# A change to a kernel

A Trainium2 kernel in raw Bass. Each change is traced through the code before it is run; then its result is given, and at the end why.

## The inputs

From the reference program:

~~~python
kernel_name = 'mk_adaln_attn_ffn_d2_seqx_r4_9a3875'
~~~

The reference program's inputs, by name, type and shape:

~~~text
x: float32 [4, 512, 256]
cond_1024: float32 [4, 256]
L0_cond_w_q: float32 [256, 256]
L0_cond_b_q: float32 [256]
L0_cond_w_k: float32 [256, 256]
L0_cond_b_k: float32 [256]
L0_cond_w_v: float32 [256, 256]
L0_cond_b_v: float32 [256]
L0_cond_w_o: float32 [256, 256]
L0_cond_b_o: float32 [256]
L0_cond_w_f1: float32 [256, 1024]
L0_cond_b_f1: float32 [1024]
L0_cond_w_f2: float32 [1024, 256]
L0_cond_b_f2: float32 [256]
L0_cond_w_ada: float32 [256, 1536]
L0_cond_b_ada: float32 [1536]
L0_attn_q1_w: float32 [256, 256]
L0_attn_q2_w: float32 [256, 256]
L0_attn_k1_w: float32 [256, 256]
L0_attn_k2_w: float32 [256, 256]
L0_attn_v_w: float32 [512, 256]
L0_attn_c_w: float32 [256, 512]
L0_attn_subln_w: float32 [32]
L0_attn_lq1: float32 [16]
L0_attn_lk1: float32 [16]
L0_attn_lq2: float32 [16]
L0_attn_lk2: float32 [16]
L0_attn_bn_gamma: float32 [256]
L0_attn_bn_beta: float32 [256]
L0_cond2_base_layer: float32 [256, 256]
L0_cond2_w1: float32 [256, 256]
L0_cond2_b1: float32 [256]
L0_cond2_w2: float32 [256, 4096]
L0_cond2_b2: float32 [4096]
L0_cond2_ln_g: float32 [256]
L0_cond2_ln_b: float32 [256]
L0_ffn_gate_w: float32 [8, 256]
L0_ffn_W1: float32 [8, 256, 1024]
L0_ffn_b1: float32 [8, 1024]
L0_ffn_W2: float32 [8, 1024, 256]
L0_ffn_b2: float32 [8, 256]
L0_ffn_sW1: float32 [256, 1024]
L0_ffn_sb1: float32 [1024]
L0_ffn_sW2: float32 [1024, 256]
L0_ffn_sb2: float32 [256]
L1_cond_W_f: float32 [256, 256]
L1_cond_b_f: float32 [256]
L1_cond_W_i: float32 [256, 256]
L1_cond_b_i: float32 [256]
L1_cond_W_h: float32 [256, 256]
L1_cond_b_h: float32 [256]
L1_attn_Wqkv: float32 [768, 256]
L1_attn_bqkv: float32 [768]
L1_attn_Wout: float32 [256, 256]
L1_attn_bout: float32 [256]
L1_attn_proj: float32 [16, 16, 64]
L1_cond2_W_z: float32 [256, 256]
L1_cond2_U_z: float32 [256, 256]
L1_cond2_C_z: float32 [256, 256]
L1_cond2_b_z: float32 [256]
L1_cond2_W_r: float32 [256, 256]
L1_cond2_U_r: float32 [256, 256]
L1_cond2_C_r: float32 [256, 256]
L1_cond2_b_r: float32 [256]
L1_cond2_W: float32 [256, 256]
L1_cond2_U: float32 [256, 256]
L1_cond2_C: float32 [256, 256]
L1_cond2_b: float32 [256]
L1_ffn_W_in: float32 [2040, 256]
L1_ffn_b_in: float32 [2040]
L1_ffn_W_out: float32 [256, 2040]
~~~

## The kernel

This version passes the check below. Parts that the changes do not touch are left out, as marked.

~~~python
import math
from contextlib import ExitStack
import numpy as np
import concourse.bass as bass
from concourse import mybir
F32 = mybir.dt.float32
F16 = mybir.dt.float16
BF16 = mybir.dt.bfloat16
U32 = mybir.dt.uint32
ALU = mybir.AluOpType
ACT = mybir.ActivationFunctionType
X_AXIS = mybir.AxisListType.X
P = 128
B, T, D = 4, 512, 256
TOK = B * T
DC = D // P
# ... lines 17 to 27 left out
class Steps:
    def __init__(self, eng, sem):
        self.eng, self.sem, self.n = eng, sem, 0
    def __call__(self, ins):
        self.n += 1
        ins.then_inc(self.sem, 1)
        self.eng.wait_ge(self.sem, self.n)
class Asks:
    def __init__(self, eng, out, back):
        self.eng, self.out, self.back, self.n = eng, out, back, 0
# ... lines 38 to 43 left out
    def call(self):
        self.n += 1
        self.eng.sem_inc(self.out, 1)
    def hear(self):
        self.eng.wait_ge(self.back, self.n)
class Answers:
    def __init__(self, eng, asked, back):
        self.eng, self.asked, self.back, self.n = eng, asked, back, 0
    def __call__(self, out, in_, func, **kw):
        self.hear()
        self.tell(self.eng.activation(out, in_, func, **kw))
    def hear(self):
        self.n += 1
        self.eng.wait_ge(self.asked, self.n)
    def tell(self, ins):
        ins.then_inc(self.back, 1)
    def call(self):
        self.eng.sem_inc(self.back, 1)
class Phase:
# ... lines 63 to 78 left out
    def sb(self, name, shape, dt=F32):
        return self.ctx.enter_context(self.nc.sbuf_tensor(f"{self.tag}_{name}", shape, dt))
    def ps(self, name, shape, dt=F32):
        return self.ctx.enter_context(self.nc.psum_tensor(f"{self.tag}_{name}", shape, dt))
    def rejoin(self):
        self.nc.all_engine_barrier(sems_to_clear=range(self.held[0].num, self.held[-1].num + 1))
class EarlyWeights:
    def __init__(self, nc, ctx, tag, loaded):
        self.nc, self.ctx, self.tag, self.loaded = nc, ctx, tag, loaded
    def sb(self, name, shape):
        return self.ctx.enter_context(self.nc.sbuf_tensor(f"{self.tag}_{name}", shape, F32))
def make_constants(nc, ctx):
    ident = ctx.enter_context(nc.sbuf_tensor("ident", [P, P], F32))
    ones = ctx.enter_context(nc.sbuf_tensor("ones", [P, P], F32))
    with ExitStack() as inner:
        ph = Phase(nc, inner, "const")
        (ph.zeroed,) = ph.semaphores("zeroed")
# ... lines 96 to 121 left out
NT = TOK // P
# ... lines 123 to 149 left out
        last = v.scalar_tensor_tensor(out=y[:, t, :], in0=x[:, t, :], scalar=mv[:, t, 0:1], in1=scale1,
                                      op0=ALU.subtract, op1=ALU.mult)
    step(last)
    for t in tiles:
        last = v.scalar_tensor_tensor(out=y[:, t, :], in0=y[:, t, :], scalar=cols.alpha[:, t:t + 1], in1=shift,
                                      op0=ALU.mult, op1=ALU.add)
# ... lines 156 to 159 left out
        last = act.activation(junk[:, t % TT, :], y[:, t, :], ACT.Square, accum_out=cols.y2[:, t:t + 1])
# ... lines 161 to 167 left out
        last = v.scalar_tensor_tensor(out=junk[:, t % TT, :], in0=x[:, t, :], scalar=1.0, in1=y[:, t, :], op0=ALU.mult,
                                      op1=ALU.mult, accum_out=cols.xz[:, t:t + 1])
# ... lines 170 to 189 left out
        last = v.tensor_scalar(x[:, t, :], x[:, t, :], cols.ca[:, t:t + 1], None, ALU.mult)
    step(last)
    for t in tiles:
        last = v.scalar_tensor_tensor(out=x[:, t, :], in0=y[:, t, :], scalar=cols.cb[:, t:t + 1], in1=x[:, t, :],
                                      op0=ALU.mult, op1=ALU.add)
    return last
def hyperbolic_block(nc, K, io, spare, xcT):
    ident, ones = K
    with ExitStack() as ctx:
        ph = Phase(nc, ctx, "hyp")
        (ph.x0_loaded, ph.x1_loaded, ph.x2_loaded, ph.x3_loaded, ph.cond_loaded, ph.qkv_loaded, ph.weights, ph.late_loaded,
         ph.dve_step, ph.act_step, ph.asked, ph.answered, ph.selected, ph.ada_done, ph.ada_moved, ph.y_ready,
         ph.turned, ph.turn_read, ph.qkv_done, ph.qkv_read, ph.squared, ph.sq_read, ph.scaled, ph.heads_turned, ph.heads_read,
         ph.filled, ph.scores_ready, ph.probs_ready, ph.values_done, ph.out_ready, ph.out_copied, ph.out_turned, ph.out_read,
         ph.o_ready, ph.tok_done, ph.tok_read, ph.h_done, ph.h_read, ph.norms_done, ph.norms_moved, ph.limits_done,
         ph.moved) = ph.semaphores(
# ... lines 206 to 208 left out
            "filled", "scores_ready", "probs_ready", "values_done", "out_ready", "out_copied", "out_turned", "out_read",
            "o_ready", "tok_done", "tok_read", "h_done", "h_read", "norms_done", "norms_moved", "limits_done",
            "moved")
        ph.x_loaded = (ph.x0_loaded, ph.x1_loaded, ph.x2_loaded, ph.x3_loaded)
# ... lines 213 to 235 left out
def hyp_project(nc, ph, io, K, x, y, ada, cols, mv, bn, junk, qk, v, loose, late):
    ident, ones = K
    wo, wf1, bo, bf1, bf2 = late
    QKV = 3 * D
    with ExitStack() as inner:
        def sb(name, shape):
            return inner.enter_context(nc.sbuf_tensor("hyp_" + name, shape, F32))
# ... lines 243 to 268 left out
        with nc.Block() as block:
# ... lines 270 to 341 left out
            def _(act):
# ... lines 343 to 348 left out
                for b in range(B):
                    act.wait_ge(ph.ada_done, b + 2)
                    act.copy(ada[:, b, :, :].rearrange("p k d -> p (k d)"), ada_ps(b).rearrange("p a n -> p (a n)")
                             ).then_inc(ph.ada_moved, 1)
                def move(b):
                    act.wait_ge(ph.turned, b + 1)
                    act.copy(aT[:, :, :], aT_ps).then_inc(ph.turn_read, 1)
# ... lines 356 to 366 left out
                def move_heads(b):
                    for k in range(2):
                        for hg in range(HG):
                            act.wait_ge(ph.heads_turned, 2 * HG * b + HG * k + hg + 1)
                            act.copy(qk[:, b, k, hg, :], heads_ps(b, k, hg)).then_inc(ph.heads_read, 1)
# ... lines 372 to 469 left out
def hyp_attend(nc, ph, ident, qk, v, o, norms, work, oT):
    UNITS = B * HG * TT
    SLOTS, RING = 3, 4
    with ExitStack() as inner:
# ... lines 474 to 478 left out
        with nc.Block() as block:
            @block.tensor
            def _(pe):
# ... lines 482 to 502 left out
                def turn(n):
                    pe.wait_ge(ph.out_copied, n + 1)
                    if n >= 1:
                        pe.wait_ge(ph.out_read, n)
# ... lines 507 to 527 left out
            def _(dve):
                step = Steps(dve, ph.dve_step)
                for n in range(B * HG):
# ... lines 531 to 540 left out
                    dve.tensor_tensor(to, four[:, :, :, 0:HD], rsum[:, :, :].unsqueeze(3).to_broadcast([P, TT, 4, HD]), ALU.mult
                                      ).then_inc(ph.out_read, 1)
                    dve.wait_ge(ph.out_read, n + 1)
                    if hg == HG - 1:
                        mine = o[:, TT * b:TT * b + TT, :].rearrange("p t (h d) -> p t h d", d=HD)
                        dve.tensor_tensor(work, mine, mine, ALU.mult).then_inc(ph.o_ready, 1)
                        dve.wait_ge(ph.o_ready, 2 * b + 1)
                        dve.tensor_reduce(norms[:, TT * b:TT * b + TT, :], work, X_AXIS, ALU.add).then_inc(ph.o_ready, 1)
                        dve.wait_ge(ph.o_ready, 2 * b + 2)
        ph.rejoin()
def hyp_finish(nc, ph, io, K, wo, bo, wf1, bf1, bf2, ada, x, y, cols, lanes, mv, bn, head_norms, junk, xcT):
    ident, ones = K
    HRING = 3
    WO_BANKS = (2, 4, 6, 0)
    with ExitStack() as inner:
        def sb(name, shape):
            return inner.enter_context(nc.sbuf_tensor("hyp_" + name, shape, F32))
# ... lines 558 to 572 left out
        with nc.Block() as block:
# ... lines 574 to 641 left out
            def _(act):
# ... lines 643 to 645 left out
                for b in range(B):
# ... lines 647 to 649 left out
                    act.copy(aT[:, b % 2, :, :], turn_ps).then_inc(ph.turn_read, 1)
# ... lines 651 to 659 left out
                def turn_out(b):
                    act.wait_ge(ph.turned, B + b + 1 if b < 3 else B + b + 2)
                    act.copy(aT[:, b % 2, :, :], turn_ps).then_inc(ph.turn_read, 1)
# ... lines 663 to 668 left out
                def move_sums(b):
                    act.wait_ge(ph.norms_done, b + 1)
                    act.copy(sums[:, :], norm_ps).then_inc(ph.norms_moved, 1)
# ... lines 672 to 811 left out
    ident, ones = K
    with ExitStack() as ctx:
        ph = Phase(nc, ctx, "diff")
# ... lines 815 to 900 left out
def diff_stream(nc, ph, ident, ones, one, eps, affine, weigh, wqk, wv, wc, sub, mx, blank, nowhere, slots, xcT, x1T):
    with ExitStack() as inner:
        sb = lambda name, shape: inner.enter_context(nc.sbuf_tensor(f"diff_{name}", shape, F32))
# ... lines 904 to 932 left out
        with nc.Block() as block:
# ... lines 934 to 1054 left out
            def _(act):
# ... lines 1056 to 1061 left out
                for i in range(-AHEAD, ITEMS + 7):
                    done_batch, rel = finished(i)
                    for s in range(STEPS):
# ... lines 1065 to 1074 left out
                        if s == 0 and i + AHEAD < ITEMS:
                            act.wait_ge(ph.proj_ready, 2 * (i + AHEAD) + 1)
                            act.copy(qk[:, (i + AHEAD) % (AHEAD + 1), 0, :], mix[:, :]).then_inc(ph.proj_taken, 1)
# ... lines 1078 to 1092 left out
                        if v_tiles(i, s):
                            b, t = v_tiles(i, s)
                            act.wait_ge(ph.v_ready, TT * b + t + 1)
                            act.copy(v[:, b % 2, t, :, :], mix[:, :].rearrange("p (h d) -> p h d", d=VD)).then_inc(ph.v_taken, 1)
                        if s == 4 and 0 <= i - 1 < ITEMS:
                            act.wait_ge(ph.summed, i)
                            act.copy(sumT[:, :], mix[:, :]).then_inc(ph.sums_taken, 1)
                        if done_batch is not None and 2 <= rel <= 5 and s == 3:
                            k = rel - 2
                            act.wait_ge(ph.y_turned, 4 * done_batch + k + 1)
                            act.copy(yT[:, k, :], mix[:, :]).then_inc(ph.y_taken, 1)
# ... lines 1104 to 1185 left out
R = 8
E = 8
NT = TOK // P
# ... lines 1189 to 1200 left out
class ExpertWeights:
# ... lines 1202 to 1211 left out
    def load_small(self, eng, io, loaded):
        eng.dma_start(self.wg[:, :, :], io["L0_ffn_gate_w_T"].rearrange("(c p) n -> p c n", p=P)).then_inc(loaded, 16)
        eng.dma_start(self.lows[:, 0, 0:FC], io["L0_ffn_sb1_T"]).then_inc(loaded, 16)
        eng.dma_start(self.lows[:, 1:E, 0:FC], io["L0_ffn_b1_T"][1:E, :, :].rearrange("e p c -> p e c")).then_inc(loaded, 16)
        eng.dma_start(self.lows[:, E, 0:FC], io["L0_ffn_b1_T"][0, :, :]).then_inc(loaded, 16)
    def load(self, eng, io, x, loaded):
# ... lines 1218 to 1221 left out
        eng.dma_start(self.raw(x)[:, 0, :].rearrange("p (c n) -> p c n", c=DC), one.rearrange("(c p) n -> p c n", p=P)
                      ).then_inc(loaded, 16)
        eng.dma_start(self.raw(x)[:, 1, :].rearrange("p (m n) -> p m n", m=FC), two.rearrange("(m p) n -> p m n", p=P)
                      ).then_inc(loaded, 16)
def low_rank_layer(nc, K, io, scratch, experts, x1T, x2T):
    ident, ones = K
    with ExitStack() as ctx:
        ph = Phase(nc, ctx, "lora")
# ... lines 1230 to 1236 left out
        ph.weights_loaded = in_flight.semaphores(*(f"weights_loaded_{x}" for x in range(EARLY)))
# ... lines 1238 to 1413 left out
    ident, ones = K
    with ExitStack() as ctx:
        ph = Phase(nc, ctx, "moe")
# ... lines 1417 to 1428 left out
        ph.weights_loaded, ph.tile_loaded = dict(zip(range(EARLY, E + 1), flags)), flags[E + 1 - EARLY:]
# ... lines 1430 to 1432 left out
def expert_stream(nc, ph, in_flight, io, ident, ones, experts, comb, slots, pairs, rows_sent, outs_sent, scan, linear, x1T, x2T):
    ALL = NT + SLOT_TILES
    with ExitStack() as inner:
        def sb(name, shape, dt=F32):
            return inner.enter_context(nc.sbuf_tensor("moe_" + name, shape, dt))
# ... lines 1438 to 1454 left out
        xparts = shaped(linear.wout[:, :, :].rearrange("p a b -> p (a b)").bitcast(F16), 2, 2, DC, P)
# ... lines 1456 to 1459 left out
        work = carve(4, NT, E)
        hot, sums = work[:, 0:2, :, :], work[:, 2:4, :, :]
        product = shaped(work.rearrange("p a b c -> p (a b c)")[:, 0:SLOT_TILES * LOWS], SLOT_TILES, LOWS)
# ... lines 1463 to 1484 left out
        y_ps = inner.enter_context(nc.psum_tensor("moe_y_ps", [P, 2, 512], F32))
# ... lines 1486 to 1489 left out
        with nc.Block() as block:
# ... lines 1491 to 1505 left out
            def _(pe):
# ... lines 1507 to 1540 left out
                def output_turned(n):
# ... lines 1542 to 1544 left out
                    for c in range(DC):
                        for m in range(FC):
                            for i, (pw, px) in enumerate(((0, 0), (1, 0), (0, 1))):
                                last = pe.matmul(y_ps[:, n % 2, c * P:(c + 1) * P],
# ... lines 1549 to 1551 left out
                def output(n, w2):
                    pe.wait_ge(ph.out_taken, n - 1)
                    for m in range(FC):
                        if m % 4 == 0:
                            pe.wait_ge(ph.h2_ready, 2 * n + m // 4 + 1)
                        for i, (pw, px) in enumerate(((0, 0), (1, 0), (0, 1))):
                            last = pe.matmul(y_ps[:, n % 2, 0:D], hparts[n % 2][:, px, m, :], w2(pw, m * D, D),
                                             start=(i == 0 and m == 0), stop=(i == 2 and m == FC - 1))
                    last.then_inc(ph.out_ready, 1)
                for t in range(NT):
                    for c in range(DC):
                        last = pe.matmul(y_ps[:, 0, t * E:(t + 1) * E], x2T[:, c, t * P:(t + 1) * P], wg[:, c, :],
# ... lines 1564 to 1569 left out
                for n in range(ALL + 1):
# ... lines 1571 to 1586 left out
                    if n == 1:
                        pe.wait_ge(ph.made, 2)
                        pe.wait_ge(ph.ranked, 1)
                        pe.matmul(y_ps[:, 1, 0:P], below, chosen.rearrange("p t e -> p (t e)"), start=True, stop=True)
                        pe.matmul(y_ps[:, 1, P:2 * P], ones[:, :], chosen.rearrange("p t e -> p (t e)"), start=True, stop=True
# ... lines 1592 to 1605 left out
            def _(act):
# ... lines 1607 to 1615 left out
                def copy_rows(t):
# ... lines 1617 to 1619 left out
                    act.copy(rows_out[:, t % 2, :, 0:D], x_ps[:, 0:D].unsqueeze(1).to_broadcast([P, CHOICES, D])
# ... lines 1621 to 1660 left out
            def _(dve):
# ... lines 1662 to 1702 left out
                def take_out(n):
                    dve.wait_ge(ph.out_ready, n + 1)
                    if n < NT:
                        cols = x1T[:, :, n * P:(n + 1) * P]
                        dve.scalar_tensor_tensor(out=cols, in0=y_ps[:, n % 2, 0:D].rearrange("p (c q) -> p c q", c=DC),
                                                 scalar=low(n)[:, FC + 2:FC + 3], in1=cols, op0=ALU.mult, op1=ALU.add
                                                 ).then_inc(ph.out_taken, 1)
                    else:
# ... lines 1711 to 1713 left out
                        dve.tensor_scalar(yrow[:, j % 2, :], y_ps[:, n % 2, 0:D], tile_rows[:, j % 4, WEIGHT_AT:WEIGHT_AT + 1],
                                          low(n)[:, FC + 2:FC + 3], ALU.mult, ALU.mult).then_inc(ph.out_taken, 1)
                def rank():
# ... lines 1717 to 1721 left out
                    step(dve.tensor_copy(logits, y_ps[:, 0, 0:NT * E].rearrange("p (t e) -> p t e", e=E)))
# ... lines 1723 to 1726 left out
                def route():
# ... lines 1728 to 1735 left out
                    dve.sem_inc(ph.ranked, 1)
# ... lines 1737 to 1741 left out
                    step(dve.tensor_copy(totals, y_ps[:, 1, P:2 * P].rearrange("p (t e) -> p t e", e=E)))
# ... lines 1743 to 1755 left out
                    step(dve.tensor_tensor(place, place, y_ps[:, 1, 0:P].rearrange("p (t e) -> p t e", e=E), ALU.add))
# ... lines 1757 to 1773 left out
                    dve.sem_inc(ph.tiles_known, 1)
# ... lines 1775 to 1856 left out
    ident, ones = K
    with ExitStack() as inner:
        ph = Phase(nc, inner, "moe")
# ... lines 1860 to 1924 left out
class LinearWeights(EarlyWeights):
    def __init__(self, nc, ctx, loaded):
# ... lines 1927 to 1930 left out
        self.wout = self.sb("wout", [P, DC, D])
        self.bout = self.sb("bout", [P, DC])
        self.proj = self.sb("proj", [P, H // 2, P])
    def load(self, sp, io):
        for tile, n in ((self.wqkv, "Wqkv_T"), (self.wout, "Wout_T")):
# ... lines 1936 to 1941 left out
    ident, ones = K
    with ExitStack() as ctx:
        ph = Phase(nc, ctx, "scan")
# ... lines 1945 to 2047 left out
def linear_attention(nc, K, io, early, next_weights, x3T, xhT):
    ident, ones = K
    with ExitStack() as ctx:
        ph = Phase(nc, ctx, "lin")
        (ph.dve_step, ph.masked, ph.ready, ph.pe_done, ph.read_act, ph.read_dve, ph.features,
         ph.scores_ready, ph.act_copied, ph.dve_copied, ph.weights_ready, ph.out_ready, ph.out_copied, ph.out_read,
         ph.turned) = ph.semaphores(
            "dve_step", "masked", "ready", "pe_done", "read_act", "read_dve", "features",
            "scores_ready", "act_copied", "dve_copied", "weights_ready", "out_ready", "out_copied",
            "out_read", "turned")
        wqkv, bqk, bv, wout, bout, proj = early.wqkv, early.bqk, early.bv, early.wout, early.bout, early.proj
# ... lines 2059 to 2078 left out
        with nc.Fori(0, B) as b:
# ... lines 2080 to 2123 left out
            with ExitStack() as inner:
                pst = inner.enter_context(nc.psum_tensor("lin_mix2", [P, 8, 512], F32))
                with nc.Block() as block:
                    @block.tensor
                    def _(pe):
# ... lines 2129 to 2134 left out
                        for m in range(DC):
                            for c in range(DC):
                                last = pe.matmul(pst[:, 4 + m, :], wout[:, c, m * P:(m + 1) * P], yT[:, c, :],
# ... lines 2138 to 2149 left out
def lin_attend(nc, ph, ident, mask, feat, v, y):
# ... lines 2151 to 2153 left out
    with ExitStack() as inner:
# ... lines 2155 to 2160 left out
        with nc.Block() as block:
            @block.tensor
            def _(pe):
# ... lines 2164 to 2183 left out
                def turn(g):
                    pe.wait_ge(ph.out_copied, g + 1)
                    if g >= 1:
                        pe.wait_ge(ph.out_read, g)
# ... lines 2188 to 2199 left out
            def _(act):
                for p in range(PAIRS):
                    for kt in range(2):
                        for hh in range(2):
# ... lines 2204 to 2207 left out
                            act.copy(aw[:, p % 2, hh, kt, 0:SPAN[kt]], s_ps[:, u % SRING, 0:SPAN[kt]]).then_inc(ph.act_copied, 1)
            @block.vector
            def _(dve):
                step = Steps(dve, ph.dve_step)
                def finish(g):
# ... lines 2213 to 2216 left out
                    dve.tensor_tensor(y[:, :, 4 * g:4 * g + 4, :], four[:, :, :, 0:HD],
                                      norm[:, :, :].unsqueeze(3).to_broadcast([P, TT, 4, HD]), ALU.mult
                                      ).then_inc(ph.out_read, 1)
                    dve.wait_ge(ph.out_read, g + 1)
# ... lines 2221 to 2247 left out
WC = WIDTH // P
# ... lines 2249 to 2267 left out
class TreeWeights(EarlyWeights):
    def __init__(self, nc, ctx, loaded):
# ... lines 2270 to 2272 left out
        self.wout = self.sb("wout", [P, WC, D])
    def load(self, sp, io):
        sp.dma_start(self.win[:, :, :], io["L1_ffn_W_in_T"].rearrange("(c p) n -> p c n", p=P)).then_inc(self.loaded, 16)
        sp.dma_start(self.bin[:, :], rows(io["L1_ffn_b_in"])).then_inc(self.loaded, 16)
        sp.dma_start(self.wout[:, :, :], io["L1_ffn_W_out_T"].rearrange("(c p) n -> p c n", p=P)).then_inc(self.loaded, 16)
def recurrence(nc, K, io, early, next_weights, x4T, hist):
    ident, ones = K
    with ExitStack() as ctx:
        ph = Phase(nc, ctx, "gru")
# ... lines 2282 to 2389 left out
        with nc.Block() as block:
            @block.tensor
            def _(pe):
# ... lines 2393 to 2406 left out
                with pe.Fori(0, T // S) as i:
# ... lines 2408 to 2414 left out
                        product(Z_, par, (u1, u2), take1)
                        product(Z_, par, (u1,), take2, True).then_inc(ph.z_sums, 1)
                        pe.wait_ge(ph.rh1_ready, t + 1)
                        product(C_, par, (u1, u2), rh1)
                        pe.wait_ge(ph.rh2_ready, t + 1)
                        product(C_, par, (u1,), rh2, True).then_inc(ph.hh_sums, 1)
                        pe.wait_ge(ph.inputs_ready, t + 2)
                        pe.wait_ge(ph.keep1_ready, t + 2)
                        product(R_, 1 - par, (u1, u2), keep1)
                        product(Z_, 1 - par, (u1, u2), keep1)
                        pe.wait_ge(ph.keep2_ready, t + 2)
                        product(R_, 1 - par, (u1,), keep2)
            @block.scalar
            def _(act):
                raw = undo[:, :, :].bitcast(mybir.dt.int32)
                undo_r, undo_rest, undo_z, undo_c = [act.alloc_register(f"gru_undo{k}") for k in range(4)]
                for register, sign, g in ((undo_r, 0, R_), (undo_rest, 1, Z_), (undo_z, 0, Z_), (undo_c, 0, C_)):
                    act.reg_load(register, raw[0:1, sign, g:g + 1])
                with act.Fori(0, T // S) as i:
                    for s in range(S):
                        t, par = S * i + s, s % 2
                        act.wait_ge(ph.r_sums, t + 1)
                        act.activation(r[:, :], sums[:, par, R_, 0:N], ACT.Sigmoid, scale=undo_r
                                       ).then_inc(ph.r_ready, 1)
                        act.wait_ge(ph.z_sums, t + 1)
                        act.activation(rest[:, :], sums[:, par, Z_, 0:N], ACT.Sigmoid, scale=undo_rest
                                       ).then_inc(ph.z_ready, 1)
                        act.activation(z[:, :], sums[:, par, Z_, 0:N], ACT.Sigmoid, scale=undo_z
                                       ).then_inc(ph.z_ready, 1)
                        act.wait_ge(ph.hh_sums, t + 1)
                        act.activation(hh[:, :], sums[:, par, C_, 0:N], ACT.Tanh, scale=undo_c
                                       ).then_inc(ph.hh_ready, 1)
            @block.vector
            def _(dve):
                def inputs(t, par):
                    dve.tensor_copy(sums[:, par, :, 0:N], gx[:, :, :, t].squeeze(3)).then_inc(ph.inputs_ready, 1)
                dve.sem_inc(ph.kept, COPIES)
                dve.wait_ge(ph.pe_done, 1)
                inputs(slice(0, 1), 0)
                inputs(slice(1, 2), 1)
                dve.memset(keep1[:, :], 0.0).then_inc(ph.keep1_ready, 1)
                dve.memset(keep2[:, :], 0.0).then_inc(ph.keep2_ready, 1)
                dve.memset(take1[:, :], 0.0).then_inc(ph.take1_ready, 1)
                dve.memset(take2[:, :], 0.0).then_inc(ph.take2_ready, 1)
                dve.memset(h[:, S - 1, :], 0.0).then_inc(ph.h_ready, 1)
                dve.wait_ge(ph.h_ready, 1)
                with dve.Fori(0, T // S) as i:
                    for s in range(S):
                        t, par = S * i + s, s % 2
                        before = h[:, (s - 1) % S, :]
                        dve.wait_ge(ph.r_ready, t + 1)
                        dve.tensor_tensor(rh1[:, :], r[:, :], before, ALU.mult).then_inc(ph.rh1_ready, 1)
                        dve.tensor_tensor(rh[:, :], r[:, :], before, ALU.mult).then_inc(ph.rh_ready, 1)
                        dve.wait_ge(ph.rh_ready, t + 1)
                        dve.tensor_tensor(rh2[:, :], rh[:, :], rh1[:, :], ALU.subtract).then_inc(ph.rh2_ready, 1)
                        dve.wait_ge(ph.z_ready, 2 * t + 1)
                        dve.tensor_tensor(keep1[:, :], rest[:, :], before, ALU.mult).then_inc(ph.keep1_ready, 1)
                        dve.tensor_tensor(keep[:, :], rest[:, :], before, ALU.mult).then_inc(ph.keep_ready, 1)
                        dve.wait_ge(ph.keep_ready, t + 1)
                        dve.tensor_tensor(keep2[:, :], keep[:, :], keep1[:, :], ALU.subtract).then_inc(ph.keep2_ready, 1)
                        if s % KEPT == 0:
                            dve.wait_ge(ph.kept, COPIES * i + (s // KEPT + 1))
                        dve.wait_ge(ph.hh_ready, t + 1)
                        dve.scalar_tensor_tensor(out=take1[:, :], in0=hh[:, :], scalar=SCALE, in1=z[:, :], op0=ALU.mult,
                                                 op1=ALU.mult).then_inc(ph.take1_ready, 1)
                        dve.scalar_tensor_tensor(out=take[:, :], in0=hh[:, :], scalar=SCALE, in1=z[:, :], op0=ALU.mult,
                                                 op1=ALU.mult).then_inc(ph.take_ready, 1)
                        dve.wait_ge(ph.take_ready, t + 1)
                        dve.tensor_tensor(take2[:, :], take[:, :], take1[:, :], ALU.subtract).then_inc(ph.take2_ready, 1)
                        dve.tensor_tensor(h[:, s, :], take[:, :], keep[:, :], ALU.add).then_inc(ph.h_ready, 1)
                        dve.wait_ge(ph.h_ready, t + 2)
                        inputs(bass.ds(t + 2 if s < S - 2 else (t + 2) % T, 1), par)
                dve.wait_ge(ph.kept, COPIES + COPIES * T // S)
                dve.tensor_scalar(hist[:, :, :], hist[:, :, :], 1 / SCALE, None, ALU.mult)
            @block.gpsimd
            def _(pool):
                with pool.Fori(0, T // S) as i:
                    for k in range(COPIES):
                        pool.wait_ge(ph.h_ready, S * i + ((k + 1) * KEPT + 1))
                        pool.tensor_copy(hist[:, :, bass.ds(S * i + k * KEPT, KEPT)],
# ... lines 2495 to 2500 stand in the diff
        ph = Phase(nc, ctx, "tree")
        (ph.tile_copied, ph.logits_done, ph.biased, ph.dve_step, ph.silu_done, ph.masked,
         ph.turned, ph.turn_read, ph.result, ph.stored, ph.out_read) = ph.semaphores(
# ... lines 2504 to 2510 stand in the diff
        mT = ph.sb("mT", [P, WC, P])
        res = ph.sb("res", [P, 2, D])
        l_ps = ph.ps("l_ps", [P, 4, 512])
        t_ps = ph.ps("t_ps", [P, 2, 512])
        y_ps = ph.ps("y_ps", [P, 2, 512])
        with nc.Block() as block:
            @block.sync
            def _(sp):
                sp.wait_ge(early.loaded, 48)
            @block.gpsimd
            def _(pool):
                pool.memset(path[:, :, :], 1.0)
# ... lines 2523 to 2533 stand in the diff
                    pe.wait_ge(ph.tile_copied, n + 1)
                    pe.wait_ge(ph.biased, n + 1)
                    for g in range(4):
                        for c in range(DC):
                            last = pe.matmul(l_ps[:, g, :], tile[:, par, 0, c, :], win[:, c, g * 512:(g + 1) * 512],
                                             start=(c == 0), stop=(c == DC - 1))
# ... lines 2540 to 2546 stand in the diff
                        for j in range(4):
                            last = pe.transpose(t_ps[:, g % 2, j * P:(j + 1) * P],
                                                acts[:, (4 * g + j) * P:(4 * g + j + 1) * P], ident[:, :])
                        last.then_inc(ph.turned, 1)
                    pe.wait_ge(ph.out_read, n + 1)
# ... lines 2552 to 2561 stand in the diff
                pe.sem_inc(ph.result, 1)
                logits_of(0, 0)
                over_tiles(pe, work)
            @block.gpsimd
            def _(pool):
                def copy(n, par):
                    at = bass.ds(n * P, P) if not isinstance(n, int) else slice(n * P, (n + 1) * P)
# ... lines 2569 to 2578 stand in the diff
                def work(n, par, more):
                    dve.wait_ge(ph.logits_done, n + 1)
                    dve.wait_ge(ph.silu_done, n + 1)
                    dve.tensor_tensor(logits[:, :, :].rearrange("p a b -> p (a b)"),
                                      l_ps[:, :, :].rearrange("p a b -> p (a b)"), bin_[:, :], ALU.add).then_inc(ph.biased, 1)
                    dve.wait_ge(ph.biased, n + 2)
                    for d in range(DEPTH):
                        lo, k = 2 ** d - 1, 2 ** d
                        here, kids = slice(lo, lo + k), lo + k
                        dve.scalar_tensor_tensor(out=path[:, :, kids + 1:kids + 2 * k:2], in0=logits[:, :, here], scalar=0.0,
                                                 in1=path[:, :, here], op0=ALU.is_gt, op1=ALU.mult).then_inc(ph.dve_step, 1)
                        dve.wait_ge(ph.dve_step, 2 * DEPTH * n + (2 * d + 1))
                        dve.tensor_tensor(path[:, :, kids:kids + 2 * k:2], path[:, :, here],
                                          path[:, :, kids + 1:kids + 2 * k:2], ALU.subtract).then_inc(ph.dve_step, 1)
                        dve.wait_ge(ph.dve_step, 2 * DEPTH * n + (2 * d + 2))
                    dve.wait_ge(ph.silu_done, n + 2)
                    dve.tensor_tensor(acts[:, :], acts[:, :], path[:, :, :].rearrange("p a b -> p (a b)"), ALU.mult
                                      ).then_inc(ph.masked, 1)
                dve.sem_inc(ph.biased, 1)
                over_tiles(dve, work)
            @block.scalar
            def _(act):
                def silu(n):
                    act.wait_ge(ph.biased, n + 2)
                    act.wait_ge(ph.turned, 4 * n + 1)
                    act.activation(acts[:, :], logits[:, :, :].rearrange("p a b -> p (a b)"), ACT.Silu).then_inc(ph.silu_done, 1)
                def work(n, par, more):
# ... lines 2606 to 2619 stand in the diff
                silu(0)
                over_tiles(act, work)
            @block.sync
            def _(sp):
                sp.sem_inc(ph.stored, 16)
                with sp.Fori(0, NT // 2) as i:
                    for par in range(2):
                        n = 2 * i + par
                        sp.wait_ge(ph.out_read, n + 3)
                        sp.dma_start(out[bass.ds(n * P, P), :], res[:, par, :]).then_inc(ph.stored, 16)
                sp.wait_ge(ph.stored, 16 * NT + 16)
        ph.rejoin()
def padded_pairs(first, second):
    out = np.zeros((D, H // 2, 2, 2, 32), first.dtype)
    out[:, :, 0, :, :HD] = first.T.reshape(D, H // 2, 2, HD)
    out[:, :, 1, :, :HD] = second.T.reshape(D, H // 2, 2, HD)
    return out.reshape(D, H * 64)
def interleaved(q, k):
    lead = q.shape[:-1]
    return np.stack([q.reshape(*lead, H, HD), k.reshape(*lead, H, HD)], -2).reshape(*lead, 2 * D)
def feature_blocks(proj):
    out = np.zeros((P, H // 2, P), proj.dtype)
    for h in range(H):
        r = HD * (h % 8)
        out[r:r + HD, h // 2, M * (h % 2):M * (h % 2 + 1)] = proj[h]
    return out
def columns(vec):
    return np.ascontiguousarray(vec.reshape(-1, P).T)
def lay_out(inputs):
    a = {k: np.asarray(v) for k, v in inputs.items()}
    out = {k: a[k] for k in a if k.startswith("L0_cond_")}
    out["L0_cond_w_qkv"] = np.concatenate([interleaved(out.pop("L0_cond_w_q"), out.pop("L0_cond_w_k")), out.pop("L0_cond_w_v")], -1)
    out["L0_cond_b_qkv"] = np.concatenate([interleaved(out.pop("L0_cond_b_q"), out.pop("L0_cond_b_k")), out.pop("L0_cond_b_v")], -1)
    out["x"] = a["x"].reshape(TOK, D)
    out["xT"] = a["x"].reshape(TOK, D).T
    out["condT"] = a["cond_1024"].T.reshape(DC, P, B).transpose(1, 0, 2)
    out["L0_cond_b_f1_T"] = columns(a["L0_cond_b_f1"])
    for w in "qk":
        out[f"L0_attn_{w}_T"] = padded_pairs(a[f"L0_attn_{w}1_w"], a[f"L0_attn_{w}2_w"])
    for w in ("v_w", "c_w"):
        out[f"L0_attn_{w}_T"] = a["L0_attn_" + w].T
    for w in ("bn_gamma", "bn_beta"):
        out[f"L0_attn_{w}_T"] = columns(a["L0_attn_" + w])
    for w in ("lq1", "lk1", "lq2", "lk2", "subln_w"):
        out["L0_attn_" + w] = a["L0_attn_" + w]
    out["cond"] = a["cond_1024"]
    for w in ("ln_g", "ln_b", "w1", "base_layer"):
        out["L0_cond2_" + w] = a["L0_cond2_" + w]
    out["L0_cond2_b1_T"] = columns(a["L0_cond2_b1"])
    out["L0_cond2_w2_R"] = a["L0_cond2_w2"].reshape(D, 2, D, R).transpose(0, 1, 3, 2).reshape(D, 2 * R * D)
    out["L0_cond2_b2_R"] = a["L0_cond2_b2"].reshape(2, D, R).transpose(0, 2, 1).reshape(2 * R * D)
    out["L0_ffn_gate_w_T"] = a["L0_ffn_gate_w"].T
    for w in ("W1", "W2", "b2", "sW1", "sW2", "sb2"):
        out["L0_ffn_" + w] = a["L0_ffn_" + w]
    out["L0_ffn_b1_T"] = a["L0_ffn_b1"].reshape(E, FC, P).transpose(0, 2, 1)
    out["L0_ffn_sb1_T"] = columns(a["L0_ffn_sb1"])
    for w in ("W_f", "W_i", "W_h"):
        out[f"L1_cond_{w}_T"] = a["L1_cond_" + w].T
    out["L1_cond_b_T"] = np.stack([columns(a["L1_cond_" + w]) for w in ("b_f", "b_i", "b_h")], 1)
    out["L1_attn_Wqkv_T"] = a["L1_attn_Wqkv"].T
    out["L1_attn_b_T"] = columns(a["L1_attn_bqkv"])
    out["L1_attn_bv"] = a["L1_attn_bqkv"][2 * D:]
    out["L1_attn_Wout_T"] = a["L1_attn_Wout"].T
    out["L1_attn_bout_T"] = columns(a["L1_attn_bout"])
    out["L1_attn_proj_D"] = feature_blocks(a["L1_attn_proj"])
    for g in ("_r", "_z", ""):
        for w in "WUC":
            out[f"L1_cond2_{w}{g}"] = a[f"L1_cond2_{w}{g}"]
    out["L1_cond2_b_T"] = np.stack([columns(a["L1_cond2_b" + g]) for g in ("_r", "_z", "")], 1)
    nodes = lambda w: np.pad(w.reshape(TREES, NODES - 1, -1), ((0, 0), (0, 1), (0, 0))).reshape(WIDTH, -1)
    out["L1_ffn_W_in_T"] = nodes(a["L1_ffn_W_in"]).T
    out["L1_ffn_b_in"] = nodes(a["L1_ffn_b_in"])[:, 0]
    out["L1_ffn_W_out_T"] = nodes(a["L1_ffn_W_out"].T)
    return {k: np.ascontiguousarray(v) for k, v in out.items()}
def whole_program(nc, io, out):
    scratch = nc.dram_tensor("factor_rows", [B, 2 * R * D], F32, kind="Internal").ap()
    slots = nc.dram_tensor("expert_slots", [SLOT_TILES * P, ROW], F32, kind="Internal").ap()
    pairs = nc.dram_tensor("expert_pairs", [CHOICES * TOK + SLOT_TILES * P, D], F32, kind="Internal").ap()
    with ExitStack() as ctx:
        scan_loaded, linear_loaded, tree_loaded, gru_loaded = [
            ctx.enter_context(nc.semaphore(f"{n}_loaded")) for n in ("scan", "lin", "tree", "gru")]
# ... lines 2701 to 2731 left out
~~~

## The check

Each version is built for the chip and then run in the instruction-level simulator with its race detector on. The run must end, and the outputs must be finite and agree with the reference within bounds. A version can fail by a data race, a semaphore race, a deadlock, NaN or inf, wrong values, a read of memory that it has not written, or a refusal by the build. The simulator fills memory that was never written with NaN and refuses most reads of bytes that still belong to an earlier tile.

## Change 1, to the kernel above

~~~diff
--- before.py
+++ after.py
@@ -2495,6 +2495,7 @@
                                          h[:, k * KEPT:(k + 1) * KEPT, :].rearrange("p t n -> p n t")
                                          ).then_inc(ph.kept, 1)
         ph.rejoin()
+TILES_HELD = 4
 def tree_block(nc, K, early, x4T, hist, out):
     ident, ones = K
     with ExitStack() as ctx:
@@ -2504,7 +2505,7 @@
             "tile_copied", "logits_done", "biased", "dve_step", "silu_done", "masked", "turned",
             "turn_read", "result", "stored", "out_read")
         win, bin_, wout = early.win, early.bin, early.wout
-        tile = ph.sb("tile", [P, 2, 2, DC, P])
+        tile = ph.sb("tile", [P, TILES_HELD, 2, DC, P])
         logits = ph.sb("logits", [P, TREES, NODES])
         acts = ph.sb("acts", [P, WIDTH])
         path = ph.sb("path", [P, TREES, NODES])
@@ -2523,11 +2524,11 @@
         ph.rejoin()
         with nc.Block() as block:
             def over_tiles(eng, work):
-                with eng.Fori(0, NT // 2 - 1) as i:
-                    for par in range(2):
-                        work(2 * i + par, par, True)
-                work(NT - 2, 0, True)
-                work(NT - 1, 1, False)
+                with eng.Fori(0, NT // TILES_HELD - 1) as i:
+                    for par in range(TILES_HELD):
+                        work(TILES_HELD * i + par, par, 2)
+                for par in range(TILES_HELD):
+                    work(NT - TILES_HELD + par, par, min(2, TILES_HELD - 1 - par))
             @block.tensor
             def _(pe):
                 def logits_of(n, par):
@@ -2540,7 +2541,7 @@
                     last.then_inc(ph.logits_done, 1)
                 def work(n, par, more):
                     if more:
-                        logits_of(n + 1, 1 - par)
+                        logits_of(n + 1, (par + 1) % TILES_HELD)
                     pe.wait_ge(ph.masked, n + 1)
                     for g in range(4):
                         pe.wait_ge(ph.turn_read, 4 * n + max(g, 1))
@@ -2552,10 +2553,10 @@
                     for j in range(WC):
                         if j % 4 == 0:
                             pe.wait_ge(ph.turn_read, 4 * n + (j // 4 + 2))
-                        pe.matmul(y_ps[:, par, 0:D], mT[:, j, :], wout[:, j, :], start=(j == 0), stop=False,
+                        pe.matmul(y_ps[:, par % 2, 0:D], mT[:, j, :], wout[:, j, :], start=(j == 0), stop=False,
                                   skip_group_check=True)
                     for c in range(DC):
-                        last = pe.matmul(y_ps[:, par, c * P:(c + 1) * P], tile[:, par, 1, c, :], ident[:, :],
+                        last = pe.matmul(y_ps[:, par % 2, c * P:(c + 1) * P], tile[:, par, 1, c, :], ident[:, :],
                                          start=False, stop=True, skip_group_check=True)
                     last.then_inc(ph.result, 1)
                 pe.sem_inc(ph.turned, 1)
@@ -2569,10 +2570,12 @@
                     pool.tensor_copy(tile[:, par, 0, :, :], hist[:, :, at])
                     pool.tensor_copy(tile[:, par, 1, :, :], x4T[:, :, at]).then_inc(ph.tile_copied, 1)
                 def work(n, par, more):
-                    if more:
+                    if more == 2:
                         pool.wait_ge(ph.result, n + 1)
-                        copy(n + 1, 1 - par)
+                        copy(n + 2, (par + 2) % TILES_HELD)
                 copy(0, 0)
+                copy(1, 1)
+                pool.sem_inc(ph.result, 1)
                 over_tiles(pool, work)
             @block.vector
             def _(dve):
@@ -2606,14 +2609,14 @@
                     for g in range(4):
                         act.wait_ge(ph.turned, 4 * n + (g + 2))
                         if g == 0:
-                            act.wait_ge(ph.result, n + 1)
+                            act.wait_ge(ph.result, n + 2)
                         act.copy(mT[:, 4 * g:4 * g + 4, :], t_ps[:, g % 2, :].rearrange("p (a b) -> p a b", b=P)
                                  ).then_inc(ph.turn_read, 1)
                     if more:
                         silu(n + 1)
-                    act.wait_ge(ph.result, n + 2)
+                    act.wait_ge(ph.result, n + 3)
                     act.wait_ge(ph.stored, 16 * n + 16)
-                    act.copy(res[:, par, :], y_ps[:, par, 0:D]).then_inc(ph.out_read, 1)
+                    act.copy(res[:, par % 2, :], y_ps[:, par % 2, 0:D]).then_inc(ph.out_read, 1)
                 act.sem_inc(ph.silu_done, 1)
                 act.sem_inc(ph.turn_read, 1)
                 act.sem_inc(ph.out_read, 2)
~~~

### Trace

1. Hunks, in the diff's order.
 - `TILES_HELD = 4` is a new module constant.
 - `tile` goes from `[P, 2, 2, DC, P]` to `[P, TILES_HELD, 2, DC, P]` in SBUF.
 - `over_tiles` is rewritten to trips of four, with `more` now 2, 1 or 0.
 - PE `work`: `logits_of(n + 1, (par + 1) % TILES_HELD)`; `y_ps` is indexed by `par % 2` and `tile` still by `par`.
 - Pool: `work` copies tile n+2 when `more == 2`; the prologue gains `copy(1, 1)` and `pool.sem_inc(ph.result, 1)`.
 - Scalar: the two waits on `ph.result` rise by one; `res` and `y_ps` are indexed by `par % 2`.

2. Loop bounds. TOK = 4 * 512 = 2048 and NT = 2048 / 128 = 16. `Fori(0, NT // TILES_HELD - 1)` is three trips, so n = 0..11. The tail gives n = 12, 13, 14, 15 with `min(2, TILES_HELD - 1 - par)` = 2, 2, 1, 0. Pool copies n+2 for n = 0..13, that is tiles 2..15, after 0 and 1 in the prologue: sixteen copies, each once. PE takes `logits_of(n + 1)` for n = 0..14 plus the prologue's tile 0. `silu(n + 1)` runs for the same n. Slots: tile m is written to (m mod 4) and read at (m mod 4); for n = 3 the next tile goes to (3 + 1) % 4 = 0, which holds tile 4. The indices agree.

3. Space. `tile` per partition was 2*2*2*128*4 = 4096 bytes and becomes 8192, growth of 4 KiB. The printed code does not give every live buffer, so the total cannot be formed. `copy` uses `bass.ds` for a register n and a plain slice for ints; `copy(0, 0)` and `copy(1, 1)` take the slice, so both forms are already in use.

4. Can a tile slot be overwritten while PE still reads it? Pool at n does `pool.wait_ge(ph.result, n + 1)` and then writes slot (n+2) mod 4, which last held tile n-2. `result` gets one from `pe.sem_inc(ph.result, 1)`, one from `pool.sem_inc(ph.result, 1)`, and one from `last.then_inc(ph.result, 1)` per finished tile. After tile k it is k + 3. At n = 2 the wait is 3, so tile 0 is done, and slot 0 takes tile 4. At n = 7 the wait is 8: tile 5 is done, and slot 1 takes tile 9. At n = 13 the wait is 14: tile 11 is done, and slot 3 takes tile 15. The Trainium skill states that matmuls start and complete in program order, so tile n-2's increment also covers its earlier logits and identity reads. The slots are safe by total count.

5. Can PE read a slot before Pool fills it? `pe.wait_ge(ph.tile_copied, n + 1)` precedes `logits_of(n)`, and the second copy of each pair carries the increment. Each Q7 core takes its share of the first copy before the second, on its own partitions, and the instruction completes only when all eight cores are done. The x4T half of slot n is therefore covered too.

6. `mT`, `y_ps` and `res`. Scalar writes `mT` for tile n after `act.wait_ge(ph.result, n + 2)`; 2 + n means tiles 0..n-1 are done, so PE has read the old `mT`. It reads `y_ps` after n + 3, meaning tile n is done. PE enters `y_ps[:, n % 2]` after `pe.wait_ge(ph.out_read, n + 1)`; with `act.sem_inc(ph.out_read, 2)` that means tile n-2 was read. Since 4 is even, `par % 2` equals n % 2 and matches sync's `res[:, par, :]` with n = 2i + par. The `stored` wait, 16n + 16, still leaves one earlier store in flight at most by the same count. No bank is shared in a new way.

7. Deadlock? Pool's prologue waits for nothing: two copies, then the increment. Scalar's first wait, `result` ≥ 2, needs both initial increments, and both are unconditional. Pool at n = 2 waits for 3, which needs tile 0; tile 0 needs tile 1's logits, and tile 1 is already copied. At the end PE needs tile 15, released once tile 11 is done. No cycle forms.

8. Which increments can meet each `result` wait? There are now two incrementing engines. Nothing orders PE's `pe.sem_inc(ph.result, 1)` with Pool's: PE's prologue increment stands before `logits_of(0, 0)`, with no wait on Pool printed ahead of it, and Pool does not wait on PE before its own. Value 1 is therefore reached by PE's increment on one schedule and by Pool's on another.

9. Does a wait sit on that value? Pool's first trip, n = 0, waits for `result` ≥ 1. It can be met by Pool's increment while PE's is absent, or both may have landed with PE's first. In the old code only PE incremented `result`, so the wait named a single increment. Pool's own increment always precedes its wait in the program, so the data does not depend on the answer: `copy(2, 2)` goes to a slot never used before. By the check's wording, though, a wait that different increments can meet is a semaphore race in itself.

10. Do the other waits suffer the same? Scalar's `result` ≥ 2 at n = 0 would be ambiguous if tile 0's increment could stand in for Pool's. Tile 0's output matmuls wait for `turn_read`, which comes from Scalar copies issued after that very wait, so only the two initial increments can give 2. Pool's n = 1 wait for 2 likewise needs both, because tile 0 cannot finish until Scalar has seen 2. From 3 upward the increments come from PE in order. The ambiguity is confined to value 1.

11. Comparison with `kept` in `recurrence`: DVE adds COPIES and Pool adds more, also two engines. There Pool's increments wait on `h_ready`, whose first increment DVE issues after `dve.sem_inc(ph.kept, COPIES)`, so the two are ordered. That protection has no counterpart for `result`, where the initial increments are concurrent.

12. Weighing. Data placement, counts, slots and termination all hold, and wrong values or NaN have no source. The remaining fault is the pair of unordered initial increments on `ph.result` together with Pool's wait for 1. It would be met at the first trip, before any output. The doubt is whether the detector excuses a wait whose own engine has already supplied the count. The forecast is a semaphore race.

Verdict before the run: it fails with a semaphore race (chance of passing: 36 in 100).

### Result

The version passed the check. It also gave the right result on a Trainium2 chip.

## Why change 1 passed

A near version failed with a data race:

~~~text
RaceCondition: Single-core race (core 0)
WRITE(tree_tile) without proper synchronization with prior op READ(tree_tile) which is PE instruction #39692, but this WRITE is only synchronized with PE instructions through #39685.
Prior Instruction I-59013 :  PE Matmult out=[dt.float32@tree_l_ps_set+1536:[[2048, 128], [1, 512]]] in=[dt.float32@tree_win_set+1536:[[4096, 128], [1, 512]], dt.float32@tree_tile_set:[[2048, 128], [1, 128]]] start_tensor_calc=True stop_tensor_calc=False tile_size=(128, 128) tile_position=(0, 0) 
[cut]
~~~

From that version to this one:

~~~diff
--- before.py
+++ after.py
@@ -2572,5 +2572,5 @@
                 def work(n, par, more):
                     if more == 2:
-                        pool.wait_ge(ph.result, n)
+                        pool.wait_ge(ph.result, n + 1)
                         copy(n + 2, (par + 2) % TILES_HELD)
                 copy(0, 0)
~~~

The easiest place to break is Pool overwriting a tile slot that PE still reads. `copy(n + 2, (par + 2) % TILES_HELD)` overwrites the slot of tile n-2. The initial increments from PE and Pool bring `result` to 2, and tile k's last matmul raises it to k + 3. `pool.wait_ge(ph.result, n + 1)` therefore means that tile n-2 is finished: 3 at n = 2, for tile 0. The count comes from the code; the Trainium skill's TensorE page says matmuls complete in program order, so that increment also covers the tile's earlier logits reads.

The near version waits for `n`. At n = 2 the two initial increments already meet it, and tile 4 may be written over tile 0. The message fits: the read is from `tree_tile_set` at offset 0 and writes `tree_l_ps_set+1536`, so it is the g = 3, c = 0 logits matmul on slot 0. Pool is ordered only through PE #39685, short of #39692. The message names no tile; likely these are tile 0's read and tile 4's write.

Pool's waits at n = 0 and n = 1 guard nothing: slots 2 and 3 have no earlier tile.

The trace in hindsight. Step 9 went wrong: "By the check's wording, though, a wait that different increments can meet is a semaphore race in itself." The check's wording names a semaphore race but does not define one, so this rule was assumed, and step 12 let that outweigh a sound count. The printed order already spoke against it: `pool.sem_inc(ph.result, 1)` stands before Pool's own first wait for 1, so that wait is met whether or not PE's increment has landed, and `copy(2, 2)` fills an unused slot. Step 9 wrote this down and set it aside. The pass shows that this form was not flagged; the checker's exact reason is not printed.

Step 6 has a smaller error. `act.wait_ge(ph.stored, 16 * n + 16)` with the initial 16 means all n earlier stores are complete, so none is in flight, not "one earlier store in flight at most".

Step 4 did check the decisive count, and its numbers recount correctly. It named no race; the only race the trace named, at value 1 in steps 8 and 9, was not flagged.

To carry over. When a change makes a ring deeper and adds an initial increment from another engine, recount the total at the first wait that guards a reused slot. Where the waiting engine's own earlier `sem_inc` already meets a wait that guards no reused bytes, two possible increments alone are weak ground for forecasting a semaphore race.
